# A change to a kernel

A Trainium2 kernel in raw Bass. Each change is traced through the code before it is run; then its result is given, and at the end why.

## The inputs

From the reference program:

~~~python
kernel_name = 'mk_conv_preact_d2_conv_nchw128_r4_6f4025'
_drawn_inputs = setup_inputs
def setup_inputs(seed: int=0):
    np.random.seed(seed)
    _w = jnp.asarray
    def _rec_inputs():
        import jax
        import jax.numpy as jnp
        _gk = jax.random.key(seed)
        x = -7.109e-05 + 0.9999 * jax.random.normal(jax.random.fold_in(_gk, 1), (8, 32, 64, 64), jnp.float32)
        return x
    x = _rec_inputs()
    def _L0_conv_setup():
        import jax, jax.numpy as jnp
        import numpy as np
        B, CIN, COUT, NH, M1, M2, H, W = (8, 32, 32, 1, 32, 32, 64, 64)
        HC = COUT // NH
        key = jax.random.key(seed)
        k1, k2, k3 = jax.random.split(key, 3)
        x = jax.random.normal(k1, (B, CIN, H, W), jnp.float32)
        scales = jnp.asarray(0.01 * 2.0 ** np.arange(NH), jnp.float32)
        weight = jax.random.normal(k2, (NH, HC, HC, M1, M2), jnp.float32) * scales[:, None, None, None, None]
        fc_w = jax.random.normal(k3, (COUT, CIN), jnp.float32) * np.float32(np.sqrt(2.0 / (CIN + COUT)))
        fc_b = jnp.zeros((COUT,), jnp.float32)
        return {'x': x, 'weight': weight, 'fc_w': fc_w, 'fc_b': fc_b}
    _L0_conv_all = _L0_conv_setup()
    _L0_conv_in = {k: v for k, v in _L0_conv_all.items() if k in ('weight', 'fc_w', 'fc_b')}
    del _L0_conv_all
    def _L1_conv_setup():
        import jax, jax.numpy as jnp
        from jax import lax
        import numpy as np
        B, CIN, COUT, H, W = (16, 32, 32, 32, 32)
        K_NUM, KH, KW = (16, 3, 3)
        key = jax.random.key(seed)
        k1, k2, k3 = jax.random.split(key, 3)
        x = jax.random.normal(k1, (B, CIN, H, W), dtype=jnp.float32)
        dft_weight = jax.random.normal(k2, (K_NUM, COUT, CIN, KH, KW, 2), dtype=jnp.float32) * 0.1
        ksm_w = jax.random.normal(k3, (K_NUM, CIN), dtype=jnp.float32) * 0.05
        bias = jnp.zeros((COUT,), dtype=jnp.float32)
        fbm_scale = jnp.ones((1, COUT, 1, 1), dtype=jnp.float32)
        return {'x': x, 'dft_weight': dft_weight, 'ksm_w': ksm_w, 'bias': bias, 'fbm_scale': fbm_scale}
    _L1_conv_all = _L1_conv_setup()
    _L1_conv_in = {k: v for k, v in _L1_conv_all.items() if k in ('dft_weight', 'ksm_w', 'bias', 'fbm_scale')}
    del _L1_conv_all
    return {'x': x, 'L0_conv_weight': _L0_conv_in['weight'], 'L0_conv_fc_w': _L0_conv_in['fc_w'], 'L0_conv_fc_b': _L0_conv_in['fc_b'], 'L1_conv_dft_weight': _L1_conv_in['dft_weight'], 'L1_conv_ksm_w': _L1_conv_in['ksm_w'], 'L1_conv_bias': _L1_conv_in['bias'], 'L1_conv_fbm_scale': _L1_conv_in['fbm_scale']}
def setup_inputs(seed=0):
    import zlib
    import numpy as np
    out = dict(_drawn_inputs(seed))
    spreads = {'L0_conv_fc_b': (0.0, 0.1), 'L1_conv_bias': (0.0, 0.1), 'L1_conv_fbm_scale': (1.0, 0.2)}
    factors = {}
    for name, (base, spread) in spreads.items():
        noise = np.random.default_rng([zlib.crc32(name.encode()), seed]).standard_normal(out[name].shape)
        drawn = base * np.exp(spread * noise) if base else spread * noise
        out[name] = jnp.asarray(drawn.astype(out[name].dtype))
    for name, factor in factors.items():
        out[name] = (out[name] * factor).astype(out[name].dtype)
    return out
~~~

## The kernel

This version passes the check below. Parts that the changes do not touch are left out, as marked.

~~~python
from contextlib import ExitStack
import numpy as np
import concourse.bass as bass
from concourse import mybir
F32 = mybir.dt.float32
ALU = mybir.AluOpType
ACT = mybir.ActivationFunctionType
AX_X = mybir.AxisListType.X
B, C, H, W = 8, 32, 64, 64
M1 = 32
NPIX = H * W
EPS = 1e-5
K_NUM = 16
CLIP = 10.0
SLOTS = 3
WP = W + 2
UB = 16
SIN60 = float(np.sqrt(3.0) / 2)
CONSTS = ["fwd_h", "fwd_w", "pick", "inv_re", "inv_im", "inv_w", "mean_c", "eye", "spread"]
EPS1 = 128 * CONSTS.index("pick") + 96
LATE = 128 * CONSTS.index("inv_re")
MASK4 = 128 * len(CONSTS)
MASKK = MASK4 + 4
NCONST = MASKK + 4
TAP_N = 9 * 32 + 1
DFT_READ = 12
P_FC, P_KSM, P_FCB, P_BIAS, P_SCALE, P_SCALE_ROW = 0, 32, 48, 49, 50, 51
NPARAM = P_SCALE_ROW + 32
def constants():
# ... lines 30 to 33 left out
    def put(name, a):
        k = 128 * CONSTS.index(name)
        out[:, k:k + 128] = a.reshape(128, 128)
# ... lines 37 to 47 left out
    put("fwd_w", a)
    for name, (fr, fi) in (("inv_re", (np.cos, lambda t: -np.sin(t))), ("inv_im", (np.sin, np.cos))):
        a = np.zeros((2, 8, 4, 2, 2, H))
        for x in range(2):
            for ml in range(8):
                for mg in range(4):
                    t = th * (8 * mg + ml) * h
                    a[x, ml, mg, 0, x] = fr(t)
                    a[x, ml, mg, 1, x] = fi(t)
        put(name, a)
    a = np.zeros((2, 2, M1, 2, W))
# ... lines 59 to 63 left out
    put("mean_c", np.tile(np.eye(32), (4, 4)) / NPIX)
    put("eye", np.tile(np.eye(32), (4, 4)))
# ... lines 66 to 76 left out
    out[:, EPS1] = EPS
    return out.astype(np.float32)
def spectral_then_attention_conv(nc, x, w_modes, dft_w, params, consts, out):
    with ExitStack() as ctx:
        def sb(name, n):
            return ctx.enter_context(nc.sbuf_tensor(name, [128, n], F32))
        def sem(name):
            return ctx.enter_context(nc.semaphore(name))
# ... lines 85 to 103 left out
        def const(name):
            k = 128 * CONSTS.index(name)
            return cst[:, k:k + 128]
        mask4 = cst[:, MASK4:MASK4 + 4]
        eye32 = const("eye")[:, 0:32]
# ... lines 109 to 116 left out
        xb = w_buf[:].rearrange("p (b u w) -> p b u w", b=B, u=UB + 1)
        modes = w_buf[:, 0:8192].rearrange("p (ml n xo) -> p ml n xo", xo=64, ml=4)
        bd = [t.rearrange("p (g x n b r) -> p g x n b r", n=M1, x=2, b=B, g=4)
              for t in (bd_buf[:], r_buf[:], x_buf[:, 0:4096], x_buf[:, 4096:8192])]
        zn = [t_buf[:, 4096 + 512 * n:4608 + 512 * n].rearrange("p (n b r) -> p n b r", n=M1, b=B) for n in range(8)]
        ost = bd_buf[:, 0:2048].rearrange("p (s n) -> p s n", s=2)
        def own_blocks(n):
            return (0, 1) if n % 2 else (0,)
        def x_part(k):
            return xh[:, k // 2, 8 * (k % 2):8 * (k % 2) + 8]
        def x_squares(k):
            at = 1024 * (k % 2)
            return q_buf[:, at:at + 1024].rearrange("p (c q w) -> p c q w", q=2, w=W)
        mixed = q_buf[:].rearrange("p (nl b ml g) -> p nl b ml g", nl=8, b=B, ml=8)
        r_modes = r_buf[:].rearrange("p (g o y n) -> p g o y n", g=2, y=2, o=32)
        tap_n = taps[:].rearrange("p (k n) -> p k n", k=4)
# ... lines 133 to 143 left out
        slot = [ctx.enter_context(nc.psum_tensor(f"slot{i}", [128, 1024], F32)) for i in range(SLOTS)]
        small = ctx.enter_context(nc.psum_tensor("small", [128, 512], F32))
        aggp = ctx.enter_context(nc.psum_tensor("aggp", [128, 512], F32))
        stat_bank = aggp, small
        fwd_h_in = sem("fwd_h_in"); cst_in = sem("cst_in"); prm_in = sem("prm_in")
        fwd_w_in = sem("fwd_w_in")
        xh_in = [sem(f"xh_in{k}") for k in range(16)]
        modes_in = [sem(f"modes_in{k}") for k in range(4)]
        xr_in = [sem(f"xr_in{k}") for k in range(4)]
        dft_in = sem("dft_in")
        xb_in = [sem(f"xb_in{b}") for b in range(B)]
        stored = [sem(f"stored{k}") for k in range(2)]
        f1_done = sem("f1_done"); stat_done = sem("stat_done"); f2_done = sem("f2_done")
        mix_done = sem("mix_done"); fc_done = sem("fc_done"); i1_done = sem("i1_done")
        i2_done = sem("i2_done"); sum_done = sem("sum_done"); logits_done = sem("logits_done")
        spread_done = sem("spread_done"); agg_done = sem("agg_done")
        conv_done = sem("conv_done"); bias_done = sem("bias_done")
        sq_ready = sem("sq_ready"); y_act = sem("y_act"); std_ready = sem("std_ready")
        mixed_ready = sem("mixed_ready"); r_act = sem("r_act"); t_act = sem("t_act")
        sq2_ready = sem("sq2_ready"); std2_ready = sem("std2_ready"); exp_ready = sem("exp_ready")
        w1_ready = sem("w1_ready"); out_act = sem("out_act")
        y_dve = sem("y_dve"); sq_used = sem("sq_used"); mixed_dve = sem("mixed_dve")
        var_ready = sem("var_ready"); bd_ready = sem("bd_ready"); fcd_ready = sem("fcd_ready")
        r_dve = sem("r_dve"); t_dve = sem("t_dve"); xa_ready = sem("xa_ready"); out_dve = sem("out_dve")
        kern_ready = sem("kern_ready")
        var2_ready = sem("var2_ready"); pool_ready = sem("pool_ready"); mdiag_ready = sem("mdiag_ready")
        sigmoid_ready = sem("sigmoid_ready"); num_ready = sem("num_ready"); ksum_ready = sem("ksum_ready")
        bias_ready = sem("bias_ready")
        att_ready = sem("att_ready"); w0_ready = sem("w0_ready"); pads_ready = sem("pads_ready")
        dve = sem("dve_done")
        ones_ready = sem("ones_ready"); stat_read = sem("stat_read"); zn_ready = sem("zn_ready"); bd_act = sem("bd_act")
        bd_zero = sem("bd_zero"); w_zero = sem("w_zero"); pool = sem("pool_done"); taps_ready = sem("taps_ready")
        users = [("f2", 0), ("f2", 1)] + [("f1", k) for k in range(8)] + [("f2", 2)]
        users += [("mix", k) for k in range(4)]
        users += [("fc", k) for k in range(4)]
        users += [("i1", k) for k in range(5)] + [("i2", k) for k in range(4)]
        users += [("i1", k) for k in range(5, 8)] + [("i2", k) for k in range(4, 8)]
        users += [("conv", b) for b in range(B)]
        slot_of = {}
        for u in users:
            slot_of[u] = len(slot_of) % SLOTS
        slot_of.update({("f1", k): 2 for k in range(8)})
        slot_of.update({("f2", k): k for k in range(3)})
        slot_of.update({("mix", k): k % 3 for k in range(4)})
        first = users.index(("fc", 0))
        slot_of.update({u: (slot_of["f2", 2] + n) % SLOTS for n, u in enumerate(users[first:])})
        freed = {"f1": lambda k: [(y_act, k + 1), (y_dve, k + 1)],
                 "f2": lambda k: [(bd_ready, 2 * (k + 1))],
                 "mix": lambda k: [(mixed_dve, 2 * k + 2)] if k < 3 else [(mixed_ready, 1), (mixed_dve, 7)],
                 "fc": lambda k: [(r_act, 2 * (k + 1)), (r_dve, 2 * (k + 1))],
                 "i1": lambda k: [(t_act, k + 1), (t_dve, k + 1)],
                 "i2": lambda k: [(xa_ready, 2 * (k + 1))],
                 "conv": lambda k: [(out_act, k + 1), (out_dve, k + 1)]}
        def take_slot(pe, user):
            before = [u for u in users[:users.index(user)] if slot_of[u] == slot_of[user]]
            if before:
                stage, k = before[-1]
                for s, v in freed[stage](k):
                    pe.wait_ge(s, v)
            return slot[slot_of[user]]
        def f2_bank(k, xx):
            if k == 3:
                return (aggp, small)[xx][:]
            return slot[slot_of["f2", k]][:, 512 * xx:512 * xx + 512]
        def mixed_part(ml, xx):
            ps = slot[slot_of["mix", ml]][:, 512 * xx:512 * xx + 512]
            return mixed[:, :, :, 4 * xx + ml, :], ps.rearrange("p (nl b g) -> p nl b g", nl=8, b=B)
        def turned(k, half, g):
            dst = r_modes[:, g].rearrange("p o y (nq nl) -> p y nq o nl", nq=4)[:, :, :, :, 2 * k + half]
            c0 = 512 * half + 256 * g
            return dst, slot[slot_of["fc", k]][:, c0:c0 + 256].rearrange("p (y q o) -> p y q o", y=2, q=4)
        def columns(k, side):
            g, c0 = k // 4, 8 * (k % 4)
            return (t_rows[:, g, :, :, c0 + 4 * side:c0 + 4 * side + 4],
                    slot[slot_of["i1", k]][:, 512 * side:512 * side + 512].rearrange("p (c x h) -> p x h c", c=4, x=2))
        def y_part(k, q):
            s, c0 = k // 2, 16 * (k % 2)
            return (y_rows[:, 2 * s + q, :, c0:c0 + 16],
                    slot[slot_of["f1", k]][:, 512 * q:512 * q + 512].rearrange("p (c f) -> p f c", c=16))
        def load_rows(eng, k, q):
            b, c0 = 2 * (k // 2) + q, 16 * (k % 2)
            eng.dma_start(x_part(k)[:, :, q, :], x[b, c0:c0 + 16].rearrange("(c x) h w -> (x h) c w", x=2)
                          ).then_inc(xh_in[2 * k + q], 16)
        block = ctx.enter_context(nc.Block())
        @block.sync
        def _(sp):
            sp.dma_start(cst[:, 0:128], consts[:, 0:128]).then_inc(fwd_h_in, 16)
            for k in range(8):
                for q in range(2):
                    load_rows(sp, k, q)
                if k == 1:
                    sp.dma_start(cst[:, 128:EPS1 + 1], consts[:, 128:EPS1 + 1]).then_inc(fwd_w_in, 16)
            for ml in range(4):
                for q in range(4):
                    sp.dma_start(modes[:, ml, 8 * q:8 * q + 8].rearrange("p n xo -> p (n xo)"), w_modes[ml, q]
                                 ).then_inc(modes_in[ml], 16)
                if ml == 1:
                    sp.dma_start(cst[:, LATE:NCONST], consts[:, LATE:NCONST]).then_inc(cst_in, 16)
            for kg in range(4):
                sp.dma_start(dft_sb[:, 576 * kg:576 * kg + 576],
                             dft_w[4 * kg:4 * kg + 4].rearrange("kl o i kh kw z -> (kl o) (i kh kw z)")).then_inc(dft_in, 16)
            sp.dma_start(prm[:], params).then_inc(prm_in, 16)
            sp.wait_ge(f1_done, 16)
            sp.wait_ge(sq_ready, 9)
            for b in (0, 2, 1, 3, 4, 6, 5, 7):
                if b in (0, 4):
                    sp.wait_ge(mix_done, 6 if b == 0 else 8)
                for j in range(4):
                    sp.dma_start(xr[32 * j:32 * j + 32, b],
                                 x[b].rearrange("c (u j) w -> j c u w", j=4)[j]).then_inc(xr_in[2 * (b // 4) + b % 2], 16)
            for n, b in enumerate((0, 2, 1, 3, 4, 6, 5, 7)):
                sp.wait_ge(xa_ready, 4 * (n // 2 + 1))
                sp.dma_start(xb[0:64, b, 1:UB + 1, 1:W + 1], xa[64:128, b, :, 1:W + 1]).then_inc(xb_in[b], 16)
                sp.dma_start(xb[64:128, b, 0:UB, 1:W + 1], xa[0:64, b, :, 1:W + 1]).then_inc(xb_in[b], 16)
            for b in range(B):
                sp.wait_ge(out_act, b + 1)
                parts = 2 if b == B - 1 else 1
                for n in range(parts):
                    if n == parts - 1:
                        sp.wait_ge(out_dve, b + 1)
                    us = slice(UB // parts * n, UB // parts * (n + 1))
                    for j in range(4):
                        sp.dma_start(out[b].rearrange("c (u j) w -> j c u w", j=4)[j, :, us],
                                     ost[32 * j:32 * j + 32, b % 2].rearrange("c (u w) -> c u w", w=W)[:, us]
                                     ).then_inc(stored[b % 2], 16)
            sp.wait_ge(stored[0], 16 * 4 * (B // 2))
            sp.wait_ge(stored[1], 16 * 4 * (B // 2 + 1))
        @block.gpsimd
        def _(gp):
            for n, (ap, value) in enumerate(((ones_re[:], 0.0), (ones_re[0:64], 1.0), (ones_par[:], 0.0),
                                             (ones_par[0:64, 0:128:2], 1.0), (ones_par[64:128, 1:128:2], 1.0))):
                nc.gpsimd.memset(ap, value).then_inc(ones_ready, 1)
                gp.wait_ge(ones_ready, n + 1)
            nc.gpsimd.memset(bd_buf[:], 0.0).then_inc(bd_zero, 1)
            gp.wait_ge(bd_zero, 1)
# ... lines 279 to 285 left out
            gp.wait_ge(sq_ready, 9)
            gp.wait_ge(bd_ready, 1)
            nc.gpsimd.memset(x_buf[:, 0:4096], 0.0).then_inc(bd_zero, 1)
            gp.wait_ge(bd_zero, 3)
            nc.gpsimd.memset(x_buf[:, 4096:8192], 0.0).then_inc(bd_zero, 1)
            gp.wait_ge(bd_zero, 4)
            gp.wait_ge(dft_in, 64)
            gp.wait_ge(mix_done, 2)
            a = dft_sb.rearrange("p (k u v z) -> p z v u k", u=3, v=3, z=2)
            steps = 0
            def step(ins):
                nonlocal steps
                steps += 1
                ins.then_inc(pool, 1)
                gp.wait_ge(pool, steps)
            def tt(o, p, q, op):
                step(nc.gpsimd.tensor_tensor(o, p, q, op))
            def scaled(o, p, f):
                step(nc.gpsimd.tensor_scalar(o, p, f, None, ALU.mult))
            def n3(t):
                return dft_t[:, t, :].rearrange("p (u k) -> p u k", u=3)
            for z in range(2):
                tt(n3(z), a[:, z, 1], a[:, z, 2], ALU.add)
# ... lines 309 to 321 left out
            def row(kh):
                return tap[:, :, 3 * kh:3 * kh + 3, :].rearrange("p k t i -> p t k i")
            def by_kernel(t):
                return t.rearrange("p v (k i) -> p v k i", k=4)
            tt(n3(0), re[:, 1], re[:, 2], ALU.add)
            tt(n3(1), im[:, 1], im[:, 2], ALU.subtract)
# ... lines 328 to 335 left out
        def _(act):
            def copy_y(k):
                act.wait_ge(f1_done, 2 * k + 1)
                act.activation(*y_part(k, 0), ACT.Copy).then_inc(y_act, 1)
            def square_x(k, *qs):
                sq, src = x_squares(k), x_part(k)
                for q in qs:
                    act.wait_ge(xh_in[2 * k + q], 16)
                if len(qs) == 1:
                    sq, src = sq[:, :, qs[0]], src[:, :, qs[0]]
                if k >= 2:
                    act.wait_ge(sq_used, k - 1)
                act.activation(sq, src, ACT.Square).then_inc(sq_ready, 1)
            for k in range(7):
                square_x(k, 0, 1)
                copy_y(k)
            square_x(7, 0)
            square_x(7, 1)
            copy_y(7)
            act.wait_ge(var_ready, 1)
            act.activation(std1, var1, ACT.Sqrt, bias=cst[:, EPS1:EPS1 + 1]).then_inc(std_ready, 1)
            def blocks(n):
                k, xx = divmod(n, 2)
                act.wait_ge(zn_ready, n + 1)
                if k >= 2:
                    act.wait_ge(bd_zero, k + 1)
                for g in range(len(own_blocks(n)), 4):
                    ps = slice(32 * g, 32 * g + 32)
                    ins = act.activation(bd[k][ps, g, xx], zn[n][ps], ACT.Copy)
                ins.then_inc(bd_act, 1)
            act.wait_ge(bd_zero, 2)
            for n in range(8):
                blocks(n)
            act.wait_ge(mix_done, 7)
            act.activation(*mixed_part(3, 0), ACT.Copy).then_inc(mixed_ready, 1)
            for k in range(4):
                act.wait_ge(fc_done, 2 * k + 1)
                for g in range(2):
                    act.activation(*turned(k, 0, g), ACT.Copy).then_inc(r_act, 1)
            def copy_t(k):
                act.wait_ge(i1_done, k + 1)
                if k == 0:
                    act.wait_ge(pool, DFT_READ)
                act.activation(*columns(k, 0), ACT.Copy).then_inc(t_act, 1)
            def squares(k, n):
                g, x, half = k // 4, (k // 2) % 2, k % 2
                act.wait_ge(xa_ready, 2 * k + 2)
                for y in range(2):
                    if n >= 1:
                        act.wait_ge(sq2_ready, 2 * n - 1 + y)
                    act.activation(sq_trash[:, 512 * y:512 * y + 512].rearrange("p (u w) -> p u w", u=8),
                                   xa[:, 4 * g + 2 * y + x, 8 * half:8 * half + 8, 1:W + 1], ACT.Square,
                                   accum_out=part[:, g, 1, 2 * y + x, half:half + 1]).then_inc(sq2_ready, 1)
            def finish_stats(g):
                act.wait_ge(var2_ready, g + 1)
                act.activation(g2["std"][:, g], g2["var"][:, g], ACT.Sqrt).then_inc(std2_ready, 1)
            def softmax(g):
                z = soft[0:K_NUM, 32 * g:32 * g + 32]
                act.wait_ge(logits_done, g + 1)
                act.activation(z[:, 0:4], small[0:K_NUM, 64:68], ACT.Exp, scale=-1.0 / NPIX).then_inc(exp_ready, 1)
                act.wait_ge(sigmoid_ready, g + 1)
                act.activation(z[:, 12:16], z[:, 8:12], ACT.Exp).then_inc(exp_ready, 1)
            def weights(g):
                act.wait_ge(kern_ready, g + 1)
                kt = kern[:, 576:864]
                for i in range(4):
                    for kh in range(3):
                        j = kh + 1
                        act.activation(conv_w[1][32 * j:32 * j + 32, 96 * (4 * g + i):96 * (4 * g + i) + 96],
                                       kt[32 * i:32 * i + 32, 96 * kh:96 * kh + 96], ACT.Copy).then_inc(w1_ready, 1)
            def out_copy(b):
                act.wait_ge(conv_done, 2 * b + 1)
                if b % 4 == 0:
                    act.wait_ge(bias_ready, b // 4 + 1)
                if b >= 2:
                    act.wait_ge(stored[b % 2], 64 * (b // 2))
                act.activation(ost[:, b % 2, 0:512], slot[slot_of["conv", b]][:, 0:512], ACT.Identity,
                               bias=g2["btot"][:, b // 4, b % 4:b % 4 + 1]).then_inc(out_act, 1)
            for k in range(5):
# ... lines 415 to 434 left out
        def _(v):
            done = 0
            def chain(ins):
                nonlocal done
                done += 1
                ins.then_inc(dve, 1)
                v.wait_ge(dve, done)
            def copy_y(k):
                v.wait_ge(f1_done, 2 * k + 2)
                nc.vector.tensor_copy(*y_part(k, 1)).then_inc(y_dve, 1)
            def sum_squares(k, q=None):
                sq, dst = x_squares(k), row_sq[:, k // 2, 8 * (k % 2):8 * (k % 2) + 8]
                if q is not None:
                    sq, dst = sq[:, :, q], dst[:, :, q]
                v.wait_ge(sq_ready, k + 1 + (q or 0))
                nc.vector.tensor_reduce(dst, sq, AX_X, ALU.add).then_inc(sq_used, 1)
            def pick(s):
                v.wait_ge(stat_done, s + 1)
                nc.vector.tensor_tensor(picked[:], stat_bank[s % 2][:, 0:96], const("pick")[:, 0:96],
                                        ALU.mult).then_inc(stat_read, 1)
                v.wait_ge(stat_read, s + 1)
                nc.vector.tensor_reduce(msq1[:, 2 * s:2 * s + 2], picked[:, 64:96].rearrange("p (c q) -> p q c", q=2),
                                        AX_X, ALU.add)
                chain(nc.vector.tensor_reduce(mean1[:, 2 * s:2 * s + 2], picked[:, 0:64].rearrange("p (b c) -> p b c", b=2),
                                              AX_X, ALU.add))
# ... lines 460 to 465 left out
                    pick(k // 2 - 1)
            sum_squares(7, 0)
            sum_squares(7, 1)
            copy_y(7)
            pick(2)
            pick(3)
            chain(nc.vector.tensor_tensor(tmp1, mean1, mean1, ALU.mult))
            nc.vector.tensor_tensor(var1, msq1, tmp1, ALU.subtract).then_inc(var_ready, 1)
            v.wait_ge(std_ready, 1)
            chain(nc.vector.reciprocal(rstd1, std1))
            def operand(n):
                k, xx = divmod(n, 2)
                z = f2_bank(k, xx).rearrange("p (b r n) -> p n b r", r=2, b=B)
                rstd = rstd1.unsqueeze(1).unsqueeze(3).broadcast_to([128, M1, B, 2])
                v.wait_ge(f2_done, n + 1)
                nc.vector.tensor_tensor(zn[n], z, rstd, ALU.mult).then_inc(zn_ready, 1)
                if k >= 2:
                    v.wait_ge(bd_zero, k + 1)
                for g in own_blocks(n):
                    ps = slice(32 * g, 32 * g + 32)
                    ins = nc.vector.tensor_tensor(bd[k][ps, g, xx], z[ps], rstd[ps], ALU.mult)
                if n == 0:
                    chain(ins)
                    chain(nc.vector.scalar_tensor_tensor(out=dc1, in0=mean1, scalar=float(NPIX), in1=rstd1,
                                                         op0=ALU.mult, op1=ALU.mult))
                    dc = bd[0][0:32, 0, 0, 0, :, 0]
                    ins = nc.vector.tensor_tensor(dc, dc, dc1[0:32], ALU.subtract)
                ins.then_inc(bd_ready, 1)
            v.wait_ge(bd_zero, 2)
            for n in range(8):
                operand(n)
            def copy_mixed(ml, xx):
                v.wait_ge(mix_done, 2 * ml + xx + 1)
                nc.vector.tensor_copy(*mixed_part(ml, xx)).then_inc(mixed_dve, 1)
            for ml in range(3):
                copy_mixed(ml, 0)
                copy_mixed(ml, 1)
            v.wait_ge(cst_in, 16)
            v.wait_ge(prm_in, 16)
            nc.vector.tensor_tensor(fc_diag[:].rearrange("p (q o) -> p q o", q=4),
                                    prm[:, P_FC:P_FC + 32].unsqueeze(1).broadcast_to([128, 4, 32]),
                                    mask4.unsqueeze(2).broadcast_to([128, 4, 32]),
                                    ALU.mult).then_inc(fcd_ready, 1)
            chain(nc.vector.tensor_tensor(bconst[:, 0:1], prm[:, P_BIAS:P_BIAS + 1], prm[:, P_SCALE:P_SCALE + 1], ALU.mult))
            chain(nc.vector.tensor_tensor(bconst[:, 0:1], bconst[:, 0:1], prm[:, P_FCB:P_FCB + 1], ALU.add))
            copy_mixed(3, 1)
            for k in range(4):
                v.wait_ge(fc_done, 2 * k + 2)
                for g in range(2):
                    nc.vector.tensor_copy(*turned(k, 1, g)).then_inc(r_dve, 1)
            def copy_t(k):
                v.wait_ge(i1_done, k + 1 if k < 7 else 9)
                if k == 0:
                    v.wait_ge(pool, DFT_READ)
                nc.vector.tensor_copy(*columns(k, 1)).then_inc(t_dve, 1)
            def add_x(k):
                g, x, half = k // 4, (k // 2) % 2, k % 2
                v.wait_ge(i2_done, k + 1)
                ps = slot[slot_of["i2", k]][:].rearrange("p (u y w) -> p u y w", u=8, y=2)
                for y in range(2):
                    b = 4 * g + 2 * y + x
                    us = slice(8 * half, 8 * half + 8)
                    nc.vector.scalar_tensor_tensor(
                        out=xa[:, b, us, 1:W + 1], in0=ps[:, :, y, :], scalar=mean1[:, b:b + 1],
                        in1=xr[:, b, us, :], op0=ALU.subtract, op1=ALU.add,
                        accum_out=part[:, g, 0, 2 * y + x, half:half + 1]).then_inc(xa_ready, 1)
            def bcast(ap, *shape):
                whole = list(ap.shape) + list(shape)
                for _ in shape:
                    ap = ap.unsqueeze(len(ap.shape))
                return ap.broadcast_to(whole)
            def row_sums(g):
                v.wait_ge(xa_ready, 8 * (g + 1))
                chain(nc.vector.tensor_reduce(g2["rowsum"][:, g], part[:, g, 0], AX_X, ALU.add))
            def variance(g):
                mean, msq = avg[:, g, 0], avg[:, g, 1]
                v.wait_ge(sum_done, g + 1)
                chain(nc.vector.tensor_reduce(avg[:, g], small[:, 32:48].rearrange("p (s b h) -> p s b h", s=2, b=4),
                                              AX_X, ALU.add))
                chain(nc.vector.tensor_tensor(g2["t"][:, g], mean, mean, ALU.mult))
                nc.vector.scalar_tensor_tensor(out=g2["var"][:, g], in0=msq, scalar=EPS, in1=g2["t"][:, g],
                                               op0=ALU.add, op1=ALU.subtract).then_inc(var2_ready, 1)
            def pooled(g):
                chain(nc.vector.scalar_tensor_tensor(out=g2["centred"][:, g], in0=avg[:, g, 0], scalar=-float(NPIX // 4),
                                                     in1=g2["rowsum"][:, g], op0=ALU.mult, op1=ALU.add))
                v.wait_ge(std2_ready, g + 1)
                chain(nc.vector.reciprocal(g2["rstd"][:, g], g2["std"][:, g]))
                nc.vector.tensor_tensor(g2["pool"][:, g], g2["centred"][:, g], g2["rstd"][:, g], ALU.mult).then_inc(pool_ready, 1)
            def scales(g):
                nc.vector.tensor_tensor(g2["mdiag"][:, g], avg[:, g, 0], mask4, ALU.mult).then_inc(mdiag_ready, 1)
                chain(nc.vector.tensor_tensor(g2["rdiag"][:, g], g2["rstd"][:, g], mask4, ALU.mult))
                chain(nc.vector.tensor_reduce(rd1, g2["rdiag"][:, g], AX_X, ALU.add))
                chain(nc.vector.scalar_tensor_tensor(out=g2["const"][:, g], in0=mean1[:, 4 * g:4 * g + 4],
                                                     scalar=bconst[:, 0:1], in1=avg[:, g, 0], op0=ALU.add, op1=ALU.add))
                chain(nc.vector.tensor_scalar(scale_in[:], scale_row, rd1, None, ALU.mult))
            def sigmoid(g):
                z = soft[0:K_NUM, 32 * g:32 * g + 32]
                v.wait_ge(exp_ready, 2 * g + 1)
                chain(nc.vector.tensor_scalar(z[:, 4:8], z[:, 0:4], 1.0, None, ALU.add))
                nc.vector.reciprocal(z[:, 8:12], z[:, 4:8]).then_inc(sigmoid_ready, 1)
            def by_group(g):
                z = soft[0:K_NUM, 32 * g:32 * g + 32]
                v.wait_ge(exp_ready, 2 * g + 2)
                nc.vector.tensor_tensor(z[:, 16:32].rearrange("p (k b) -> p k b", k=4),
                                        z[:, 12:16].unsqueeze(1).broadcast_to([K_NUM, 4, 4]),
                                        cst[0:K_NUM, MASKK:MASKK + 4].unsqueeze(2).broadcast_to([K_NUM, 4, 4]),
                                        ALU.mult).then_inc(num_ready, 1)
            def attention(g):
                v.wait_ge(spread_done, g + 1)
                nc.vector.tensor_tensor(
                    att_diag.rearrange("p (k b o) -> p k b o", b=4, k=4),
                    small[:, 128:144].rearrange("p (k b) -> p k b", k=4).unsqueeze(3).broadcast_to([128, 4, 4, 32]),
                    eye32.unsqueeze(1).unsqueeze(1).broadcast_to([128, 4, 4, 32]), ALU.mult).then_inc(att_ready, 1)
            def kernels(g):
                k0, k1, kt, ks = kern[:, 0:288], kern[:, 288:576], kern[:, 576:864], kern[:, 864:896]
                taps_of = kt.rearrange("p (t o) -> p t o", t=9)
                v.wait_ge(agg_done, g + 1)
                chain(nc.vector.reciprocal(rsum, aggp[:, 288:289]))
                chain(nc.vector.tensor_scalar(k0, aggp[:, 0:288], rsum, CLIP, ALU.mult, ALU.min))
                chain(nc.vector.transpose(k1, k0))
                if g:
# ... lines 587 to 598 left out
            def pads(g):
                bs = slice(4 * g, 4 * g + 4)
                mean = avg[:, g, 0]
                nc.vector.tensor_copy(xa[:, bs, :, 0:WP:WP - 1], bcast(mean, UB, 2))
                nc.vector.tensor_copy(xb[:, bs, :, 0:WP:WP - 1], bcast(mean, UB + 1, 2))
                nc.vector.tensor_copy(xb[0:64, bs, 0, 1:W + 1], bcast(mean[0:64], W))
                nc.vector.tensor_copy(xb[64:128, bs, UB, 1:W + 1], bcast(mean[64:128], W)).then_inc(pads_ready, 1)
            def bias_total(g):
                v.wait_ge(bias_done, g + 1)
                nc.vector.tensor_tensor(g2["btot"][:, g], g2["const"][:, g], small[:, 160:164],
                                        ALU.subtract).then_inc(bias_ready, 1)
            def out_copy(b):
                v.wait_ge(conv_done, 2 * b + 2)
                if b % 4 == 0:
                    v.wait_ge(bias_ready, b // 4 + 1)
                if b >= 2:
                    v.wait_ge(stored[b % 2], 64 * (b // 2))
                nc.vector.tensor_scalar(ost[:, b % 2, 512:1024], slot[slot_of["conv", b]][:, 512:1024],
                                        g2["btot"][:, b // 4, b % 4:b % 4 + 1], None, ALU.add).then_inc(out_dve, 1)
            for k in range(5):
# ... lines 619 to 657 left out
        def _(pe):
            def f1(k):
                ps = slot[slot_of["f1", k]]
                for q in range(2):
                    pe.wait_ge(xh_in[2 * k + q], 16)
                    if k:
                        pe.wait_ge((y_act, y_dve)[q], k)
                    for i in range(8):
                        col = 512 * q + 64 * i
                        for ri in range(2):
                            last = pe.matmul(ps[64 * ri:64 * ri + 64, col:col + 64], x_part(k)[:, i, q, :],
                                             const("fwd_h")[:, 64 * ri:64 * ri + 64], start=True, stop=True)
                    last.then_inc(f1_done, 1)
            def sums(s):
                pe.wait_ge(y_act, 2 * s + 2)
                pe.wait_ge(y_dve, 2 * s + 2)
                if s >= 2:
                    pe.wait_ge(stat_read, s - 1)
                pe.matmul(stat_bank[s % 2][:, 0:64], ones_re[:], y_rows[:, 2 * s:2 * s + 2, 0, :], start=True, stop=True)
                pe.wait_ge(sq_used, 2 * s + 2 if s < 3 else 9)
                pe.matmul(stat_bank[s % 2][:, 64:96], ones_par[:], row_sq[:, s].rearrange("p c q -> p (c q)"),
                          start=True, stop=True).then_inc(stat_done, 1)
            def f2_part(k, xx, s):
                ps = f2_bank(k, xx)
                ml = 4 * xx + k
                for b in (2 * s, 2 * s + 1):
                    col, f = 64 * b, 4 * ml
                    if k:
                        last = pe.matmul(ps[:, col:col + 64], y_rows[:, b, f:f + 4, :].rearrange("w g c -> w (g c)"),
                                         const("fwd_w")[:, 0:64], start=True, stop=True)
                        continue
                    for h in range(2):
                        last = pe.matmul(ps[64 * h:64 * h + 64, col:col + 64],
                                         y_rows[:, b, f + 2 * h:f + 2 * h + 2, :].rearrange("w g c -> w (g c)"),
                                         const("fwd_w")[:, 0:64], start=True, stop=True)
                if s == 3:
                    last.then_inc(f2_done, 1)
            def f2(k):
                if k == 2:
                    take_slot(pe, ("f2", k))
                for xx in range(2):
                    if k == 3:
                        pe.wait_ge(stat_read, 3 + xx)
                    for s in range(4):
                        f2_part(k, xx, s)
            def pair(k, s):
                f2_part(k, 0, s)
                f2_part(k, 1, s)
            def mix(ml):
                ps = take_slot(pe, ("mix", ml))
                pe.wait_ge(bd_ready, 2 * (ml + 1))
                pe.wait_ge(bd_act, 2 * (ml + 1))
                pe.wait_ge(modes_in[ml], 64)
                for xx in range(2):
                    for nl in range(8):
                        col = 512 * xx + 64 * nl
                        for nq in range(4):
                            n = 8 * nq + nl
                            last = pe.matmul(ps[32 * nq:32 * nq + 32, col:col + 64], modes[:, ml, n, 32 * xx:32 * xx + 32],
                                             bd[ml][:, :, xx, n].rearrange("p g b r -> p b g r"), start=True, stop=True)
                    last.then_inc(mix_done, 1)
            def fc(k):
                ps = take_slot(pe, ("fc", k))
                for half in range(2):
                    for bb in range(4):
                        last = pe.matmul(ps[:, 512 * half + 128 * bb:512 * half + 128 * bb + 128],
                                         mixed[:, 2 * k + half, 2 * bb:2 * bb + 2].rearrange("p b m g -> p (b m g)"),
                                         fc_diag[:], start=True, stop=True)
                    last.then_inc(fc_done, 1)
            def i1(k):
                ps = take_slot(pe, ("i1", k))
                g, c0 = k // 4, 8 * (k % 4)
                for i in range(8):
                    for ri, matrix in ((0, "inv_re"), (1, "inv_im")):
                        last = pe.matmul(ps[64 * ri:64 * ri + 64, 128 * i:128 * i + 128],
                                         r_modes[:, g, c0 + i].rearrange("p y n -> p (y n)"), const(matrix),
                                         start=True, stop=True)
                    if k == 7 and i == 3:
                        last.then_inc(i1_done, 1)
                last.then_inc(i1_done, 1)
            def i2(k, bank):
                ps = take_slot(pe, ("i2", k)) if bank == 0 else slot[slot_of["i2", k]]
                g, x, u0 = k // 4, (k // 2) % 2, 8 * (k % 2)
                for u in range(4 * bank, 4 * bank + 4):
                    h = 4 * (u0 + u)
                    last = pe.matmul(ps[:, 128 * u:128 * u + 128],
                                     t_rows[:, g, x, h:h + 4, :].rearrange("p j c -> p (j c)"), const("inv_w"),
                                     start=True, stop=True)
                if bank == 1:
                    last.then_inc(i2_done, 1)
            def sum_rows(g):
                pe.wait_ge(xa_ready, 8 * (g + 1))
                pe.wait_ge(sq2_ready, 8 * (g + 1))
                if g:
                    pe.wait_ge(bias_ready, g)
                pe.matmul(small[:, 32:48], const("mean_c"), part[:, g].rearrange("p s b h -> p (s b h)"),
                          start=True, stop=True).then_inc(sum_done, 1)
            def logits(g):
                pe.wait_ge(pool_ready, g + 1)
                pe.matmul(small[0:K_NUM, 64:68], prm[:, P_KSM:P_KSM + K_NUM], g2["pool"][:, g], start=True,
                          stop=True).then_inc(logits_done, 1)
            def spread(g):
                pe.wait_ge(num_ready, g + 1)
                pe.matmul(small[:, 128:144], const("spread")[0:K_NUM], soft[0:K_NUM, 32 * g + 16:32 * g + 32],
                          start=True, stop=True).then_inc(spread_done, 1)
            def aggregate(g):
                pe.wait_ge(att_ready, g + 1)
                if g == 0:
                    pe.wait_ge(taps_ready, 1)
                for kg in range(4):
                    last = pe.matmul(aggp[:, 0:TAP_N], att_diag[:, 128 * kg:128 * kg + 128], tap_n[:, kg],
                                     start=(kg == 0), stop=(kg == 3))
                last.then_inc(agg_done, 1)
            def mean_through_kernels(g):
                pe.wait_ge(ksum_ready, g + 1)
                pe.wait_ge(mdiag_ready, g + 1)
                for j in range(4):
                    last = pe.matmul(small[32 * j:32 * j + 32, 160:164], kern[:, 864:896], g2["mdiag"][:, g],
                                     start=True, stop=True)
                last.then_inc(bias_done, 1)
            def conv(b, half):
                if half == 0:
# ... lines 780 to 785 left out
                    pe.wait_ge(xb_in[b], 32)
                    take_slot(pe, ("conv", b))
                ps = slot[slot_of["conv", b]]
                u0 = 8 * half
                for kw in range(3):
                    for j, (r, src, u) in enumerate(((1, xb, u0), (0, xa, u0), (1, xa, u0), (0, xb, u0 + 1))):
                        last = pe.matmul(ps[32 * j:32 * j + 32, 512 * half:512 * half + 512], cw[r][:, b, kw, :],
                                         src[:, b, u:u + 8, kw:kw + W], start=(kw == 0), stop=(kw == 2))
                last.then_inc(conv_done, 1)
            pe.wait_ge(fwd_h_in, 16)
            for k in range(3):
                f1(k)
            pe.wait_ge(fwd_w_in, 16)
            pe.wait_ge(ones_ready, 5)
            sums(0)
            pair(0, 0)
            f1(3)
            f1(4)
            sums(1)
            pair(0, 1)
            f1(5)
            f1(6)
            f1(7)
            sums(2)
            sums(3)
            for k in range(2):
                for s in range(2 - 2 * k, 4):
                    pair(k, s)
            f2(2)
            mix(0)
            f2(3)
            for ml in range(1, 4):
                mix(ml)
            pe.wait_ge(fcd_ready, 1)
            for k in range(4):
                if k == 0:
                    pe.wait_ge(mixed_ready, 1)
                    pe.wait_ge(mixed_dve, 7)
                    pe.wait_ge(cst_in, 16)
                fc(k)
            pe.wait_ge(r_act, 7)
            pe.wait_ge(r_dve, 7)
            for k in range(4):
                i1(k)
            pe.wait_ge(r_act, 8)
            pe.wait_ge(r_dve, 8)
            i1(4)
            pe.wait_ge(t_act, 4)
            pe.wait_ge(t_dve, 4)
            for k in range(4):
                i2(k, 0)
                i2(k, 1)
            i1(5)
            i1(6)
            sum_rows(0)
            i1(7)
            pe.wait_ge(t_act, 8)
            pe.wait_ge(t_dve, 8)
            i2(4, 0)
            logits(0)
            i2(4, 1)
            i2(5, 0)
            spread(0)
            i2(5, 1)
            aggregate(0)
            for k in (6, 7):
                i2(k, 0)
                i2(k, 1)
# ... lines 854 to 870 left out
_OUT = (B, C, H, W)
def kernel(**inputs):
    import concourse.bacc as bacc
    from concourse.bass_utils import run_bass_kernel_spmd as run
    def array(name):
        return np.ascontiguousarray(np.asarray(inputs[name]))
    scale = array("L1_conv_fbm_scale").reshape(C)
    params = np.concatenate([array("L0_conv_fc_w").T, array("L1_conv_ksm_w").T, array("L0_conv_fc_b").reshape(C, 1),
                             array("L1_conv_bias").reshape(C, 1), scale.reshape(C, 1), np.tile(scale, (C, 1))], axis=1)
    modes = array("L0_conv_weight")[0].reshape(C, C, 4, 2, 4, M1).transpose(2, 0, 4, 5, 3, 1)
    modes = modes.reshape(128, 4, 4, 512).transpose(1, 2, 0, 3)
    arrays = {"x": array("x"), "w_modes": np.ascontiguousarray(modes), "dft_w": array("L1_conv_dft_weight"),
              "params": np.tile(params, (4, 1)), "consts": constants()}
    nc = bacc.Bacc("TRN2", target_bir_lowering=False, num_devices=1)
    args = [nc.dram_tensor(n, a.shape, F32, kind="ExternalInput").ap() for n, a in arrays.items()]
    out = nc.dram_tensor("out", _OUT, F32, kind="ExternalOutput").ap()
    spectral_then_attention_conv(nc, *args, out)
    r = run(nc, [arrays], core_ids=[0])
    return r.results[0]["out"]
~~~

## The check

Each version is built for the chip and then run in the instruction-level simulator with its race detector on. The run must end, and the outputs must be finite and agree with the reference within bounds. A version can fail by a data race, a semaphore race, a deadlock, NaN or inf, wrong values, a read of memory that it has not written, or a refusal by the build. The simulator fills memory that was never written with NaN and refuses most reads of bytes that still belong to an earlier tile. The race detector takes semaphore waits and drains, with what follows from them, as order. Queue order serves between TensorE's matmuls and transposes, except in the row-tile case below; on another engine it does not order a compute instruction's write after an earlier compute instruction's read, whatever the distance. It also counts as data races, when nothing orders them, two engines on one PSUM bank and 32-partition quadrant, reads included; two matmuls from different row tiles of one tiling mode into one bank and quadrant; and two Pool instructions in which different Q7 cores both read or both write the same 16 partitions, the cores being counted from each operand's start partition. A wait on an engine's compute instruction covers its earlier compute instructions. Most reads of SBUF or PSUM bytes last written under another tensor's name are refused, padding included.

## Change 1, to the kernel above

~~~diff
--- before.py
+++ after.py
@@ -205,9 +205,9 @@
             if k == 3:
                 return (aggp, small)[xx][:]
             return slot[slot_of["f2", k]][:, 512 * xx:512 * xx + 512]
-        def mixed_part(ml, xx):
-            ps = slot[slot_of["mix", ml]][:, 512 * xx:512 * xx + 512]
-            return mixed[:, :, :, 4 * xx + ml, :], ps.rearrange("p (nl b g) -> p nl b g", nl=8, b=B)
+        def mixed_part(ml, xx, nls=slice(0, 8)):
+            ps = slot[slot_of["mix", ml]][:, 512 * xx:512 * xx + 512] if nls.start == 0 else aggp[:]
+            return mixed[:, nls, :, 4 * xx + ml, :], ps.rearrange("p (nl b g) -> p nl b g", nl=8, b=B)[:, nls]
         def turned(k, half, g):
             dst = r_modes[:, g].rearrange("p o y (nq nl) -> p y nq o nl", nq=4)[:, :, :, :, 2 * k + half]
             c0 = 512 * half + 256 * g
@@ -247,7 +247,7 @@
             sp.wait_ge(sq_ready, 9)
             for b in (0, 2, 1, 3, 4, 6, 5, 7):
                 if b in (0, 4):
-                    sp.wait_ge(mix_done, 6 if b == 0 else 8)
+                    sp.wait_ge(mix_done, 6 if b == 0 else 9)
                 for j in range(4):
                     sp.dma_start(xr[32 * j:32 * j + 32, b],
                                  x[b].rearrange("c (u j) w -> j c u w", j=4)[j]).then_inc(xr_in[2 * (b // 4) + b % 2], 16)
@@ -368,6 +368,8 @@
                 blocks(n)
             act.wait_ge(mix_done, 7)
             act.activation(*mixed_part(3, 0), ACT.Copy).then_inc(mixed_ready, 1)
+            act.wait_ge(mix_done, 9)
+            act.activation(*mixed_part(3, 1, slice(4, 8)), ACT.Copy).then_inc(mixed_ready, 1)
             for k in range(4):
                 act.wait_ge(fc_done, 2 * k + 1)
                 for g in range(2):
@@ -491,24 +493,31 @@
                     dc = bd[0][0:32, 0, 0, 0, :, 0]
                     ins = nc.vector.tensor_tensor(dc, dc, dc1[0:32], ALU.subtract)
                 ins.then_inc(bd_ready, 1)
+            def copy_mixed(ml, xx, nls=slice(0, 8)):
+                v.wait_ge(mix_done, 2 * ml + xx + 1)
+                nc.vector.tensor_copy(*mixed_part(ml, xx, nls)).then_inc(mixed_dve, 1)
             v.wait_ge(bd_zero, 2)
-            for n in range(8):
+            for n in range(4):
                 operand(n)
-            def copy_mixed(ml, xx):
-                v.wait_ge(mix_done, 2 * ml + xx + 1)
-                nc.vector.tensor_copy(*mixed_part(ml, xx)).then_inc(mixed_dve, 1)
-            for ml in range(3):
-                copy_mixed(ml, 0)
-                copy_mixed(ml, 1)
+            copy_mixed(0, 0)
+            copy_mixed(0, 1)
+            operand(4)
+            operand(5)
+            copy_mixed(1, 0)
+            copy_mixed(1, 1)
+            operand(6)
+            copy_mixed(2, 0)
             v.wait_ge(cst_in, 16)
             v.wait_ge(prm_in, 16)
             nc.vector.tensor_tensor(fc_diag[:].rearrange("p (q o) -> p q o", q=4),
                                     prm[:, P_FC:P_FC + 32].unsqueeze(1).broadcast_to([128, 4, 32]),
                                     mask4.unsqueeze(2).broadcast_to([128, 4, 32]),
                                     ALU.mult).then_inc(fcd_ready, 1)
+            operand(7)
+            copy_mixed(2, 1)
             chain(nc.vector.tensor_tensor(bconst[:, 0:1], prm[:, P_BIAS:P_BIAS + 1], prm[:, P_SCALE:P_SCALE + 1], ALU.mult))
             chain(nc.vector.tensor_tensor(bconst[:, 0:1], bconst[:, 0:1], prm[:, P_FCB:P_FCB + 1], ALU.add))
-            copy_mixed(3, 1)
+            copy_mixed(3, 1, slice(0, 4))
             for k in range(4):
                 v.wait_ge(fc_done, 2 * k + 2)
                 for g in range(2):
@@ -692,10 +701,10 @@
                                          const("fwd_w")[:, 0:64], start=True, stop=True)
                 if s == 3:
                     last.then_inc(f2_done, 1)
-            def f2(k):
+            def f2(k, *halves):
                 if k == 2:
                     take_slot(pe, ("f2", k))
-                for xx in range(2):
+                for xx in halves or (0, 1):
                     if k == 3:
                         pe.wait_ge(stat_read, 3 + xx)
                     for s in range(4):
@@ -703,19 +712,22 @@
             def pair(k, s):
                 f2_part(k, 0, s)
                 f2_part(k, 1, s)
-            def mix(ml):
-                ps = take_slot(pe, ("mix", ml))
-                pe.wait_ge(bd_ready, 2 * (ml + 1))
-                pe.wait_ge(bd_act, 2 * (ml + 1))
-                pe.wait_ge(modes_in[ml], 64)
-                for xx in range(2):
-                    for nl in range(8):
-                        col = 512 * xx + 64 * nl
-                        for nq in range(4):
-                            n = 8 * nq + nl
-                            last = pe.matmul(ps[32 * nq:32 * nq + 32, col:col + 64], modes[:, ml, n, 32 * xx:32 * xx + 32],
-                                             bd[ml][:, :, xx, n].rearrange("p g b r -> p b g r"), start=True, stop=True)
-                    last.then_inc(mix_done, 1)
+            def mix(ml, xx):
+                ps = slot[slot_of["mix", ml]]
+                if xx == 0:
+                    take_slot(pe, ("mix", ml))
+                    pe.wait_ge(modes_in[ml], 64)
+                pe.wait_ge(bd_ready, 2 * ml + xx + 1)
+                pe.wait_ge(bd_act, 2 * ml + xx + 1)
+                for nl in range(8):
+                    to, col = (aggp, 64 * nl) if (ml, xx) == (3, 1) and nl >= 4 else (ps, 512 * xx + 64 * nl)
+                    for nq in range(4):
+                        n = 8 * nq + nl
+                        last = pe.matmul(to[32 * nq:32 * nq + 32, col:col + 64], modes[:, ml, n, 32 * xx:32 * xx + 32],
+                                         bd[ml][:, :, xx, n].rearrange("p g b r -> p b g r"), start=True, stop=True)
+                    if (ml, xx, nl) == (3, 1, 3):
+                        last.then_inc(mix_done, 1)
+                last.then_inc(mix_done, 1)
             def fc(k):
                 ps = take_slot(pe, ("fc", k))
                 for half in range(2):
@@ -811,17 +823,25 @@
             for k in range(2):
                 for s in range(2 - 2 * k, 4):
                     pair(k, s)
+            mix(0, 0)
+            mix(0, 1)
             f2(2)
-            mix(0)
-            f2(3)
-            for ml in range(1, 4):
-                mix(ml)
+            mix(1, 0)
+            mix(1, 1)
+            f2(3, 0)
+            mix(2, 0)
+            f2(3, 1)
+            mix(2, 1)
+            mix(3, 0)
+            mix(3, 1)
             pe.wait_ge(fcd_ready, 1)
             for k in range(4):
                 if k == 0:
                     pe.wait_ge(mixed_ready, 1)
                     pe.wait_ge(mixed_dve, 7)
                     pe.wait_ge(cst_in, 16)
+                if k == 2:
+                    pe.wait_ge(mixed_ready, 2)
                 fc(k)
             pe.wait_ge(r_act, 7)
             pe.wait_ge(r_dve, 7)
~~~

### Trace

1. Hunks in order.
 - `mixed_part` gains `nls`. A nonzero start reads `aggp`; otherwise the slot bank.
 - Sync: the xr wait for b=4 goes from `mix_done` 8 to 9.
 - ACT: a second copy into `mixed[:, 4:8, :, 7, :]` from `aggp`, after `mix_done` 9, raising `mixed_ready` to 2.
 - DVE: operands 0..7 are interleaved with the mixed copies. `fc_diag` moves ahead of `operand(7)`, and the last copy takes nl 0..3 only.
 - PE: `f2` takes halves. `mix(ml, xx)` waits per half, and mix(3,1) sends nl 4..7 to `aggp` with an extra `mix_done`. The order is changed, and a `mixed_ready` 2 wait is added before fc(2).

2. Python forms. `f2(3, 0)` gives `halves = (0,)`, a non-empty tuple, so xx=0 runs; `f2(2)` gives `()` and falls to (0, 1). `slice(0, 8)` and `slice(0, 4)` both start at 0 and read the slot; `slice(4, 8)` reads `aggp[:]`. In mix(3,1), nl=4 writes `aggp` columns 256..319 and nl=7 writes 448..511. The ACT source is the nl-split view sliced 4:8, which is columns 256..511. Source and destination are both [128, 4, 8, 4], and every byte read was written under the name `aggp`. ScalarE may read PSUM and write SBUF.

3. Count of `mix_done`: mix(0,0)=1, (0,1)=2, (1,0)=3, (1,1)=4, (2,0)=5, (2,1)=6, (3,0)=7. In mix(3,1), nl=3 gives 8 and the end gives 9. DVE waits for `2 * ml + xx + 1`: 8 for (3,1), when nl 0..3 are complete, and it reads exactly columns 512..767 of slot 0. ACT waits 7 and then 9. Matmuls complete in order, so the counts name the right instructions.

4. Does the new schedule deadlock? PE first reaches mix(0,0).
 - Its `take_slot` for slot 0 has predecessor ("f2", 0), so it needs `bd_ready` 2. DVE runs operands 0..3 first, needing `f2_done` 1..4, all issued in the pairs before. mix(0,1) needs `bd_act` 2; ACT blocks 0 and 1 need only `zn_ready` and `bd_zero` 2.
 - f2(2) needs `y_act`, `y_dve` 8: both are issued before any operand. It gives `f2_done` 5 and 6.
 - mix(1,0) needs `bd_ready` 4, mix(1,1) `bd_act` 4: operands 0..3 again.
 - DVE then copies (0,0) and (0,1) on `mix_done` 1 and 2, and runs operands 4 and 5 on `f2_done` 5 and 6 and `bd_zero` 3. Pool's memset behind that waits `sq_ready` 9 and `bd_ready` 1.
 - Copies (1,0) and (1,1) need 3 and 4, already reachable. f2(3,0) needs `stat_read` 3 and gives `f2_done` 7, which `operand(6)` wants.
 - mix(2,0) has slot 2, predecessor ("f2", 2), so `bd_ready` 6: operands 4 and 5, met. It gives `mix_done` 5 for copy (2,0).
 - f2(3,1) gives `f2_done` 8 for `operand(7)`. Before `operand(7)` DVE now waits `cst_in` and `prm_in`. Those DMAs are issued on sync before its first wait, `f1_done` 16, so no cycle passes through them.
 - mix(2,1) needs `bd_ready` 6 and `bd_act` 6; mix(3,0) needs `mixed_dve` 2, `bd_ready` 7, `bd_act` 7; mix(3,1) needs 8 and 8. `operand(7)` follows `fc_diag` with no PE wait on a later item.
 - fc waits `fcd_ready` 1, `mixed_ready` 1, `mixed_dve` 7. The DVE copies number (0,0),(0,1),(1,0),(1,1),(2,0),(2,1),(3,1) = 7. ACT's second copy needs 9, issued before fc. No cycle is found.

5. PSUM banks: can two engines meet in one bank and quadrant?
 - mix(0) over f2(0): `bd_ready` 2 covers all DVE reads, including zn; ACT reads zn from SBUF.
 - f2(2) in slot 2 follows the f1 reads through y_act and y_dve 8. mix(2,0) and mix(2,1) overwrite it after `bd_ready` 6.
 - mix(3) over mix(0): `mixed_dve` 2, both copies.
 - `aggp`: sums(2) is read by pick(2), `stat_read` 3, before f2(3,0). f2(3,0) is read by `operand(6)`, and mix(3,1) waits `bd_ready` 8, so the new write comes after those reads.
 - `small`: f2(3,1) waits `stat_read` 4, and its reader ends by `bd_ready` 8.
 - While PE writes `aggp` for nl 4..7, DVE may read slot 0 bank 1: different banks. ACT may read slot 0 bank 0 while PE writes bank 1: different banks.

6. Who writes `aggp` after ACT's new read? aggregate(0) does, late on PE. PE has passed `pe.wait_ge(mixed_ready, 2)` before fc(2), so the read is complete. DVE reads `aggp` next only after `agg_done`. Closed.

7. fc slots are 2, 0, 1, 2. fc(0) needs mix(2)'s copies, `mixed_dve` 6; fc(1) needs mix(3), `mixed_ready` 1 and `mixed_dve` 7; fc(2) needs `mixed_dve` 4. The slot part of mix(3) really is released by these, since the remaining quarter sits in `aggp`.

8. Does fc read complete data? fc(k) reads `mixed[:, 2 * k + half]`. k=0,1 take nl 0..3: ml index 7 comes from the DVE half copy (count 7), index 3 from ACT count 1. k=2,3 take nl 4..7: index 7 comes from ACT, count 2. The wait stands before fc(2). Closed exactly.

9. Early write of `mixed` into `q_buf`, which held the squares. copy (0,0) used to follow f2(2) and no longer does. Its `mix_done` 1 still follows sums(3), which waits `sq_used` 9, so every DVE read of squares is over, and through it every ACT write. ACT and DVE write disjoint nl ranges at index 7.

10. xr DMAs. `mix_done` 6 now means mix(2,1) ended, hence f2(3,0), f2(3,1) and all reads of `bd[2]`; `mix_done` 9 covers all of `bd[3]`. With the old 8, nl 4..7 would still be reading `bd[3]`; the hunk changes that to 9. Which buffer `xr` views is declared in a left-out line. Both a view of `x_buf` and one of the y rows are covered by these orders.

11. Pool's `gp.wait_ge(mix_done, 2)` formerly implied f2(2) complete, and now implies mix(0) only. Where `dft_t` lies is left out. f2(3) read y rows in all images after that same wait in the old code too, so a home in that buffer would have to avoid f2(3)'s columns; a home in bytes mix(0) frees fits the wait. Residual doubt only.

12. Early `fc_diag`: its buffer's declaration is left out; `fc_diag[:]` is used whole. Its inputs wait `cst_in` and `prm_in`, and PE reads it after `fcd_ready`. The later `bconst` pair stays chained. zn and bd writes keep their own waits, and `bd_ready` still rises in n order.

13. Semaphores: every changed count has one incrementing engine in order (`mix_done` PE, `mixed_ready` ACT, `mixed_dve` DVE). The mix matmuls keep K=128, so no row tiles differ, and each is `start=True, stop=True` on disjoint columns or partitions, so cleared bits lose no sum.

14. Weighing: no printed line yields a fault. The riskiest new access is ACT's read of `aggp` against mix(3,1) and the later aggregate; `act.wait_ge(mix_done, 9)` and `pe.wait_ge(mixed_ready, 2)` close it. The remaining risk is hidden aliasing of `dft_t` or `fc_diag`. The forecast is a pass.

Verdict before the run: it passes the check (chance of passing: 88 in 100).

### Result

The version passed the check. It also gave the right result on a Trainium2 chip.

## Why change 1 passed

A near version failed with a data race:

~~~text
PsumBankConflict: PSUM bank conflict (core 0): DVE READ(slot0) and the earlier PE WRITE(slot0) both use PSUM bank 1, partitions 0-31, and nothing orders them: the earlier instruction is PE instruction #597 and engine DVE is only synchronized with PE instructions through #584.
Prior Instruction I-1500 :  PE Matmult out=[dt.float32@slot0_set+960:[[1024, 32], [1, 64]]] in=[dt.float32@x_buf_set+4720:[[8192, 128], [2, 8], [1024, 4], [1, 2]], dt.float32@w_buf_set+6624:[[8976, 128], [1, 32]]] start_tensor_calc=True stop_tensor_calc=True tile_size=(128, 32) tile_position=(0, 0) 
[cut]
~~~

From that version to this one (the hunks that bear on the fault; 5 others are left out):

~~~diff
--- before.py
+++ after.py
@@ -207,5 +207,5 @@
             return slot[slot_of["f2", k]][:, 512 * xx:512 * xx + 512]
         def mixed_part(ml, xx, nls=slice(0, 8)):
-            ps = slot[slot_of["mix", ml]][:, 512 * xx:512 * xx + 512]
+            ps = slot[slot_of["mix", ml]][:, 512 * xx:512 * xx + 512] if nls.start == 0 else aggp[:]
             return mixed[:, nls, :, 4 * xx + ml, :], ps.rearrange("p (nl b g) -> p nl b g", nl=8, b=B)[:, nls]
         def turned(k, half, g):
@@ -711,19 +713,20 @@
                 f2_part(k, 0, s)
                 f2_part(k, 1, s)
-            def mix(ml):
-                ps = take_slot(pe, ("mix", ml))
-                pe.wait_ge(bd_ready, 2 * (ml + 1))
-                pe.wait_ge(bd_act, 2 * (ml + 1))
-                pe.wait_ge(modes_in[ml], 64)
-                for xx in range(2):
-                    for nl in range(8):
-                        col = 512 * xx + 64 * nl
-                        for nq in range(4):
-                            n = 8 * nq + nl
-                            last = pe.matmul(ps[32 * nq:32 * nq + 32, col:col + 64], modes[:, ml, n, 32 * xx:32 * xx + 32],
-                                             bd[ml][:, :, xx, n].rearrange("p g b r -> p b g r"), start=True, stop=True)
-                        if (ml, xx, nl) == (3, 1, 3):
-                            last.then_inc(mix_done, 1)
-                    last.then_inc(mix_done, 1)
+            def mix(ml, xx):
+                ps = slot[slot_of["mix", ml]]
+                if xx == 0:
+                    take_slot(pe, ("mix", ml))
+                    pe.wait_ge(modes_in[ml], 64)
+                pe.wait_ge(bd_ready, 2 * ml + xx + 1)
+                pe.wait_ge(bd_act, 2 * ml + xx + 1)
+                for nl in range(8):
+                    to, col = (aggp, 64 * nl) if (ml, xx) == (3, 1) and nl >= 4 else (ps, 512 * xx + 64 * nl)
+                    for nq in range(4):
+                        n = 8 * nq + nl
+                        last = pe.matmul(to[32 * nq:32 * nq + 32, col:col + 64], modes[:, ml, n, 32 * xx:32 * xx + 32],
+                                         bd[ml][:, :, xx, n].rearrange("p g b r -> p b g r"), start=True, stop=True)
+                    if (ml, xx, nl) == (3, 1, 3):
+                        last.then_inc(mix_done, 1)
+                last.then_inc(mix_done, 1)
             def fc(k):
                 ps = take_slot(pe, ("fc", k))
~~~

The tempting place is the last mix unit. DVE starts `copy_mixed(3, 1, slice(0, 4))` at `mix_done` 8, after nl 3, while PE still has nl 4..7 to write. In this version those four go elsewhere: `to, col = (aggp, 64 * nl) if (ml, xx) == (3, 1) and nl >= 4 else ...`, and `mixed_part` reads `aggp[:]` for them after `mix_done` 9. DVE's bank gets no further matmul before its copy has been waited for.

The near version kept all eight nl in slot 0 bank 1. Its message names PE writing `slot0_set+960`: 960 = 512 + 7·64, so xx=1, nl=7. The operand `x_buf_set+4720` agrees, being 4096 + 512 + 7·16. DVE is synchronized through #584; counting four matmuls per nl, #597 is nl 7, nq 0, exactly thirteen after nl 3's last. The DVE reader is not printed, but is likely that half copy. Its columns are disjoint from the write; the deciding rule, from the message and the Trainium skill's PSUM page, is by bank and 32-partition quadrant, not by address.

Moving into `aggp` needed its earlier reader finished (`bd_ready` 8 covers `operand(6)`) and its later writer held (`pe.wait_ge(mixed_ready, 2)` precedes `aggregate(0)`).

The trace in hindsight. The forecast was right. Step 5 decided it: nl 4..7 and DVE's source lie in different banks; steps 6 and 8 close the `aggp` reuse and the data reaching fc.

Step 2 is false in "Source and destination are both [128, 4, 8, 4]": 64 columns per nl over b=8 leave g=8, so the shape is [128, 4, 8, 8], 256 columns, matching 256..511.

The slot and semaphore counts in steps 3, 4 and 7 recount correctly. Steps 10 to 12 rested partly on left-out declarations: the homes of `xr`, `dft_t` and `fc_diag`. Step 10's "covered by these orders" and step 11's likely placement were guesses; the pass settles that the checker found no race there.

To carry over. When a copy is released halfway through a group of matmuls, check that the remaining matmuls write another PSUM bank or quadrant, since disjoint columns do not separate the engines; then check the borrowed bank's earlier readers and next writer.
